# A change to a kernel

A Trainium2 kernel in Tile. Each change is traced through the code before it is run; then its result is given, and at the end why.

## The inputs

From the reference program:

~~~python
kernel_name = 'mk_sandwich_d2_jaxref_r8_bb7b89'
~~~

The reference program's inputs, by name, type and shape:

~~~text
L0_attn_hidden_states: float32 [4, 512, 256]
L0_attn_in_proj_w: float32 [4640, 256]
L0_attn_z_bias: float32 [256]
L0_attn_conv_w: float32 [4352, 4]
L0_attn_conv_b: float32 [4352]
L0_attn_D: float32 [32]
L0_attn_out_proj_w: float32 [256, 256]
L0_attn_norm1_w: float32 [256]
L0_attn_norm2_w: float32 [256]
L0_attn_gate_w: float32 [1024, 256]
L0_attn_up_w: float32 [1024, 256]
L0_attn_down_w: float32 [256, 1024]
L0_ffn_w_router: float32 [256, 8]
L0_ffn_w_fc: float32 [8, 256, 256]
L0_ffn_w_proj: float32 [8, 256, 256]
L1_attn_in_proj_w: float32 [512, 256]
L1_attn_gate_proj_w: float32 [512, 256]
L1_attn_out_proj_w: float32 [256, 512]
L1_attn_conv_weight: float32 [512, 4]
L1_attn_conv_bias: float32 [512]
L1_attn_dt_w: float32 [8, 64]
L1_attn_dt_b: float32 [8]
L1_attn_A_log: float32 [8, 64]
L1_attn_B: float32 [8, 64]
L1_attn_C: float32 [8, 64]
L1_attn_D: float32 [8, 64]
L1_ffn_gate: float32 [8, 256]
L1_ffn_expert_bias: float32 [8]
L1_ffn_w1: float32 [8, 128, 256]
L1_ffn_w2: float32 [8, 256, 128]
L1_ffn_w3: float32 [8, 128, 256]
L1_ffn_shared_w1: float32 [128, 256]
L1_ffn_shared_w2: float32 [256, 128]
L1_ffn_shared_w3: float32 [128, 256]
~~~

## The kernel

This version passes the check below. Parts that the changes do not touch are left out, as marked.

~~~python
from contextlib import ExitStack
import concourse.bass as bass
import concourse.tile as tile
from concourse import mybir
from concourse.masks import make_identity
from concourse._compat import with_exitstack
F32 = mybir.dt.float32
BF16 = mybir.dt.bfloat16
I32 = mybir.dt.int32
AF = mybir.ActivationFunctionType
ALU = mybir.AluOpType
AX = mybir.AxisListType
PSUM = bass.MemoryType.PSUM
B, L, DM = 4, 512, 256
P = 128
NC = L // P
NH = 32
NG = 8
EPS = 1e-5
NT = 15
COLS = [
    ("norm1", 2), ("norm2", 2), ("zb", 2), ("cw", 34 * 4), ("cb", 34), ("D0", 2),
# ... lines 23 to 28 left out
NCOL = _o
# ... lines 30 to 56 left out
):
    nc = tc.nc
    V, S, G, T = nc.vector, nc.scalar, nc.gpsimd, nc.tensor
    base = ctx.enter_context(tc.tile_pool(name="base", bufs=1))
    small = ctx.enter_context(tc.tile_pool(name="small", bufs=2))
    wl = ctx.enter_context(tc.tile_pool(name="wl", bufs=1))
    shared = ctx.enter_context(tc.tile_pool(name="shared", bufs=1, space=PSUM))
    banks = [None]
    held = {"pj": 2, "dc": 2, "yA": 1, "yB": 1, "b": 2, "o": 1}
    def ps(tag, n=1):
        bufs = held[tag]
        pool = shared if tag == "dc" else banks[0]
        return pool.tile([P, n * 512], F32, tag=tag, name=f"ps_{tag}", bufs=bufs)
    xs = []
    for b in range(B):
        xt = base.tile([P, NC, DM], F32, tag=f"x{b}", name=f"x{b}")
        xs.append(xt)
    nc.sync.dma_start(out=xs[0], in_=x_in[0].rearrange("(c p) d -> p c d", p=P))
    col = base.tile([P, NCOL], F32, tag="col", name="col")
    nc.sync.dma_start(out=col, in_=cols)
    def cv(name, i=0):
        return col[:, OFF[name] + i : OFF[name] + i + 1]
    ident = base.tile([P, P], F32, tag="ident", name="ident")
    make_identity(nc, ident)
    nhalf = base.tile([P, NC], F32, tag="nhalf", name="nhalf")
    G.memset(nhalf, -0.5)
    rev = base.tile([P, 8], F32, tag="rev", name="rev")
    for i in range(8):
        G.memset(rev[:, i : i + 1], float(8 - i))
    def stats(src, s=""):
        st = small.tile([P, NC, 6], F32, tag="st" + s, name="st")
        mv = small.tile([P, NC, 2], F32, tag="mv" + s, name="mv")
        for c in range(NC):
            V.bn_stats(st[:, c, :], src[c] if isinstance(src, list) else src[:, c, :])
            V.bn_aggr(mv[:, c, :], st[:, c, :])
        return mv
    def rsqrt(src, tag):
        ve = small.tile([P, NC], F32, tag=tag + "e", name=tag + "e")
        V.tensor_scalar_add(ve, src, EPS)
        r = small.tile([P, NC], F32, tag=tag, name=tag)
        G.tensor_tensor(r, ve, nhalf, ALU.pow)
        return r
    def norm_to(dst, src, mv, r, c):
        V.tensor_scalar(dst, src, mv[:, c, 0:1], r[:, c : c + 1], ALU.subtract, ALU.mult)
    def transposed(dst, tiles, scale=None, bank="pj"):
        both = ps(bank, 2) if bank == "dc" else None
        for k in range(2):
            p = ps(bank) if both is None else both[:, k * L : (k + 1) * L]
            for c in range(NC):
                T.transpose(p[:, c * P : (c + 1) * P], tiles[c][:, k * P : (k + 1) * P], ident)
            if scale is None:
                S.copy(dst[:, k, :], p)
            else:
                S.activation(dst[:, k, :], p, AF.Copy, scale=scale(k))
    def layernorm(b, s, xn):
        mv = stats(xs[b], s)
        r = rsqrt(mv[:, :, 1], "rs" + s)
        nm = small.tile([P, NC], F32, tag="nm" + s, name="nm")
        V.scalar_tensor_tensor(nm, mv[:, :, 0], -1.0, r, ALU.mult, ALU.mult)
        for c in range(NC):
            S.activation(xn[:, c, :], xs[b][:, c, :], AF.Identity, bias=nm[:, c : c + 1], scale=r[:, c : c + 1])
    def turned(xT, xn, bank):
        transposed(xT, [xn[:, c, :] for c in range(NC)], None, bank)
    taken = [None] * B
    def add_layernorm(b, parts, s, last=False):
        mv = stats(parts, s)
        r = rsqrt(mv[:, :, 1], "rs" + s)
        off = small.tile([P, NC], F32, tag=f"off{b}", name="off")
        V.tensor_tensor(off, mv[:, :, 0], r, ALU.mult)
        if taken[b] is not None:
            V.tensor_tensor(off, off, taken[b], ALU.add)
        taken[b] = off
        if last:
            V.tensor_scalar_mul(off, off, -1.0)
        for c in range(NC):
            x = xs[b][:, c, :]
            V.scalar_tensor_tensor(x, parts[c], r[:, c : c + 1], x, ALU.mult, ALU.add)
            if last:
                S.activation(x, x, AF.Identity, bias=off[:, c : c + 1])
    def quarters(banks2):
        return [banks2[c // 2][:, (c % 2) * DM : (c % 2 + 1) * DM] for c in range(NC)]
    def conv(dst, p, w, bias):
        S.activation(dst, p, AF.Identity, bias=bias, scale=w(3))
        for s in (1, 2, 3):
            V.scalar_tensor_tensor(dst[:, s:], p[:, : L - s], w(3 - s), dst[:, s:], ALU.mult, ALU.add)
    def log1p_exp(u, e, z, bias=None):
        if bias is None:
            S.activation(e, z, AF.Abs)
        else:
            S.activation(e, z, AF.Abs, bias=bias)
        S.activation(e, e, AF.Exp, scale=-1.0)
        V.tensor_scalar_add(u, e, 1.0)
        V.scalar_tensor_tensor(e, u, -1.0, e, ALU.add, ALU.subtract)
        S.activation(u, u, AF.Ln)
        V.tensor_tensor(u, u, e, ALU.subtract)
    def top1(l, pool, tag):
        shape = [P, NC, 8]
        m = pool.tile([P, NC], F32, tag=tag + "m", name=tag + "m")
        V.tensor_reduce(m, l, AX.X, ALU.max)
        r = pool.tile(shape, F32, tag=tag + "r", name=tag + "r")
        V.tensor_tensor(r, l, m.unsqueeze(2).to_broadcast(shape), ALU.is_equal)
        V.tensor_tensor(r, r, rev.unsqueeze(1).to_broadcast(shape), ALU.mult)
        q = pool.tile([P, NC], F32, tag=tag + "q", name=tag + "q")
        V.tensor_reduce(q, r, AX.X, ALU.max)
        V.tensor_tensor(r, r, q.unsqueeze(2).to_broadcast(shape), ALU.is_equal)
        return m, r
    def top2(l, pool):
        m1, o1 = top1(l, pool, "ta")
        l2 = pool.tile([P, NC, 8], F32, tag="tl", name="tl")
        V.scalar_tensor_tensor(l2, o1, -3e38, l, ALU.mult, ALU.add)
        m2, o2 = top1(l2, pool, "tb")
        return m1, o1, m2, o2
    def router(xT, w, bank):
        p = ps(bank, 2 if bank == "dc" else 1)
        lg = p[:, : NC * 8].rearrange("p (c e) -> p c e", e=8)
        for c in range(NC):
            for k in range(2):
                T.matmul(lg[:, c, :], xT[:, k, c * P : (c + 1) * P], w[:, k, :], start=(k == 0), stop=(k == 1))
        return lg
    def by_row(wt, bank, tag):
        p = ps(bank, 2 if bank == "dc" else 1)
        for c in range(NC):
            T.transpose(p[:8, c * P : (c + 1) * P], wt[:, c, :], ident)
        wT = wk.tile([8, L], F32, tag="row", name=tag, bufs=1)
        S.copy(wT, p[:8, :L])
        d = dram.tile([8, L], F32, tag=tag, name=tag, bufs=2)
        nc.sync.dma_start(out=d, in_=wT)
        return d
    def on_all(d, e, tag, bufs):
        t = wk.tile([P, L], F32, tag=tag, name=tag, bufs=bufs)
        nc.sync.dma_start(out=t, in_=d[e : e + 1, :].to_broadcast([P, L]))
        return t
    def rows(pt):
        return pt.rearrange("p (c d) -> p c d", d=DM)
    wst = ctx.enter_context(tc.tile_pool(name="wst", bufs=1))
    dram = ctx.enter_context(tc.tile_pool(name="dram", bufs=1, space=bass.MemoryType.DRAM))
    XD = [dram.tile([L, DM], F32, tag=f"XD{i}", name=f"XD{i}") for i in range(2)]
    YS = [dram.tile([2 * L + P, DM], F32, tag=f"YS{i}", name=f"YS{i}") for i in range(2)]
    h1s = [None] * B
    def normed(b, v, vT):
        h1 = h1s[b]
        mv = stats(h1, "a")
        q = small.tile([P, NC], F32, tag="q", name="q")
        V.tensor_tensor(q, mv[:, :, 0], mv[:, :, 0], ALU.mult)
        V.tensor_tensor(q, q, mv[:, :, 1], ALU.add)
        r = rsqrt(q, "rsa")
        for c in range(NC):
            S.activation(v[:, c, :], h1[:, c, :], AF.Copy, scale=r[:, c : c + 1])
        yield 0.0, 2.6, 4.0
        transposed(vT, [v[:, c, :] for c in range(NC)], lambda k: cv("norm2", k), "dc")
        yield 1.0, 0.0, 1.8
    def feed_forward(b):
        h1 = h1s[b]
        v = wl.tile([P, NC, DM], F32, tag="v", name="v", bufs=1)
        vT = wl.tile([P, 2, L], F32, tag="vT", name="vT", bufs=1)
        yield from normed(b, v, vT)
        for half in range(2):
            hs, wds = [], []
            for f in range(half * 4, half * 4 + 4):
                we = wst.tile([P, 8, P], F32, tag="wx", name="wf", bufs=5)
                nc.sync.dma_start(out=we[:, 0:2, :], in_=w_gate[:, :, f * P : (f + 1) * P])
                nc.sync.dma_start(out=we[:, 2:4, :], in_=w_up[:, :, f * P : (f + 1) * P])
                wd = we[:, 4:6, :].rearrange("p a c -> p (a c)")
                nc.sync.dma_start(out=wd, in_=w_down[:, f, :])
                gu = ps("dc", 2)
                gp, up = gu[:, :L], gu[:, L:]
                for i, p in enumerate((gp, up)):
                    for k in range(2):
                        T.matmul(p, we[:, i * 2 + k, :], vT[:, k, :], start=(k == 0), stop=(k == 1))
                th = wl.tile([P, L], F32, tag="th", name="th", bufs=2)
                S.activation(th, gp, AF.Tanh, scale=0.5)
                V.scalar_tensor_tensor(th, th, 1.0, gp, ALU.add, ALU.mult)
                hT = wl.tile([P, L], F32, tag="hT", name="hT", bufs=5)
                V.scalar_tensor_tensor(hT, th, 0.5, up, ALU.mult, ALU.mult)
                hs.append(hT)
                wds.append(wd)
                yield 3.44, 1.5, 0.0
            for c2 in range(2):
                acc = ps("dc", 2)[:, :L]
                for i in range(2):
                    c = c2 * 2 + i
                    for f in range(4):
                        T.matmul(acc[:, i * DM : (i + 1) * DM], hs[f][:, c * P : (c + 1) * P], wds[f],
                                 start=(f == 0), stop=(f == 3))
                h = h1[:, c2 * 2 : c2 * 2 + 2, :]
                V.tensor_tensor(h, h, rows(acc), ALU.add)
                yield 3.44, 0.7, 0.0
        yield 0.0, 0.0, 0.5
        add_layernorm(b, [h1[:, c, :] for c in range(NC)], "a")
        yield 0.0, 4.5, 2.0
    def experts0(b):
        layernorm(b, "a", h1s[b])
        nc.sync.dma_start(out=XD[b % 2].rearrange("(c p) d -> p c d", p=P), in_=h1s[b])
        yield 0.0, 4.2, 2.0
        xT = wl.tile([P, 2, L], F32, tag="vT", name="xT0", bufs=1)
        turned(xT, h1s[b], "dc")
        yield 1.0, 0.0, 1.8
        lg = small.tile([P, NC, 8], F32, tag="lg", name="lg")
        V.tensor_copy(lg, router(xT, wr, "dc"))
        yield 1.8, 0.3, 0.0
        m1, o1, m2, o2 = top2(lg, small)
        hot = small.tile([P, NC, 8], BF16, tag="hot", name="hot", bufs=1)
        V.tensor_tensor(hot, o1, o2, ALU.add)
        yield 0.0, 3.4, 0.3
        p = ps("dc", 2)
        rank = p[:, 0:32].rearrange("p (c e) -> p c e", e=8)
        for c in range(NC):
# ... lines 264 to 268 left out
        full = small.tile([P, 8, 4], F32, tag="full", name="full", bufs=1)
        V.tensor_tensor(full, p[:, 32:40].unsqueeze(2).to_broadcast([P, 8, 4]),
                        steps.unsqueeze(1).to_broadcast([P, 8, 4]), ALU.is_gt)
        nt = small.tile([P, 8], F32, tag="nt", name="nt", bufs=1)
        V.tensor_reduce(nt, full, AX.X, ALU.add)
        ends = small.tile([P, 8], F32, tag="ends", name="ends", bufs=1)
        V.tensor_tensor_scan(ends, one8, nt, 0.0, ALU.mult, ALU.add)
        V.tensor_tensor(nt, ends, nt, ALU.subtract)
        pl = small.tile([P, NC, 8], F32, tag="pl", name="pl", bufs=1)
        V.scalar_tensor_tensor(pl, nt.unsqueeze(1).to_broadcast([P, NC, 8]), float(P), rank, ALU.mult, ALU.add)
        pr = small.tile([P, 2, NC, 8], F32, tag="pr", name="pr", bufs=1)
        V.tensor_tensor(pr[:, 0], o1, pl, ALU.mult)
        V.tensor_tensor(pr[:, 1], o2, pl, ALU.mult)
        at = small.tile([P, 2, NC], F32, tag="at", name="at", bufs=1)
        V.tensor_reduce(at, pr, AX.X, ALU.add)
        place = small.tile([P, 2 * NC], I32, tag="place", name="place", bufs=1)
        V.tensor_copy(place, at.rearrange("p s c -> p (s c)"))
        yield 1.0, 2.2, 0.3
        part = small.tile([P, 2, 2 * NC], I32, tag="part", name="part", bufs=1)
        V.tensor_scalar(part[:, 0], place, P - 1, None, ALU.bitwise_and)
        V.tensor_scalar(part[:, 1], place, 7, None, ALU.arith_shift_right)
        partf = small.tile([P, 2, 2 * NC], F32, tag="partf", name="partf", bufs=1)
        V.tensor_copy(partf, part)
        spot = wl.tile([P, 2 * NC, P], BF16, tag="th", name="spot", bufs=2)
        V.tensor_tensor(spot, partf[:, 0].unsqueeze(2).to_broadcast([P, 2 * NC, P]),
                        lane.unsqueeze(1).to_broadcast([P, 2 * NC, P]), ALU.is_equal)
        tl = small.tile([P, 2 * NC, NT], F32, tag="tl15", name="tl15", bufs=1)
        V.tensor_tensor(tl, partf[:, 1].unsqueeze(2).to_broadcast([P, 2 * NC, NT]),
                        lane[:, :NT].unsqueeze(1).to_broadcast([P, 2 * NC, NT]), ALU.is_equal)
        tk = small.tile([P, 2 * NC, 2, NT], BF16, tag="tk", name="tk", bufs=1)
        V.tensor_scalar(tk[:, :, 0, :], tl, mine, None, ALU.mult)
        V.tensor_tensor(tk[:, :, 1, :], tl, below.unsqueeze(2).to_broadcast([P, 2 * NC, NT]), ALU.mult)
        p = ps("dc", 2)
        for j in range(2 * NC):
            T.matmul(p[:, : 2 * NT], spot[:, j, :], tk[:, j].rearrange("p a t -> p (a t)"),
                     start=(j == 0), stop=(j == 2 * NC - 1))
        tok = small.tile([P, 2, NT], F32, tag="tok", name="tok", bufs=1)
        V.tensor_copy(tok.rearrange("p a t -> p (a t)"), p[:, : 2 * NT])
        row = small.tile([P, NT], I32, tag="dest", name="row", bufs=1)
        V.tensor_scalar(tok[:, 1], tok[:, 1], 8.0, float(P), ALU.add, ALU.mult)
        V.tensor_tensor(row, tok[:, 1], tok[:, 0], ALU.add)
        token = small.tile([P, NT], I32, tag="token", name="token", bufs=1)
        V.tensor_scalar(token, row, L - 1, None, ALU.bitwise_and)
        yield 0.6, 2.8, 0.3
        ended = small.tile([P, NT, 8], F32, tag="ended", name="ended", bufs=1)
        V.tensor_tensor(ended, lane[:, :NT].unsqueeze(2).to_broadcast([P, NT, 8]),
                        ends.unsqueeze(1).to_broadcast([P, NT, 8]), ALU.is_ge)
        ex = small.tile([P, NT], F32, tag="ex", name="ex", bufs=1)
        V.tensor_reduce(ex, ended, AX.X, ALU.add)
        V.tensor_scalar(ex, ex, 7.0, float(P), ALU.min, ALU.mult)
        wrow = small.tile([P, NT], I32, tag="wrow", name="wrow", bufs=1)
        V.tensor_scalar(wrow, ex, mine, None, ALU.add)
        V.tensor_tensor(m2, m2, m1, ALU.subtract)
        p2 = small.tile([P, NC], F32, tag="e", name="e", bufs=1)
        S.activation(p2, m2, AF.Exp)
        p1 = small.tile([P, NC], F32, tag="p1", name="p1", bufs=1)
        V.tensor_scalar_add(p1, p2, 1.0)
        V.reciprocal(p1, p1)
        V.tensor_tensor(p2, p2, p1, ALU.mult)
        x, y = XD[b % 2], YS[b % 2]
        ws, xr, hx = {}, {}, {}
        def fetch(t):
            if t < NT:
                xr[t] = wl.tile([P, DM], F32, tag="xr", name="xr", bufs=5)
                G.indirect_dma_start(out=xr[t], out_offset=None, in_=x,
                                     in_offset=bass.IndirectOffsetOnAxis(ap=token[:, t : t + 1], axis=0))
                ws[t] = wst.tile([P, 4 * DM], F32, tag="wx", name="wx", bufs=5)
                G.indirect_dma_start(out=ws[t], out_offset=None, in_=w_exp,
                                     in_offset=bass.IndirectOffsetOnAxis(ap=wrow[:, t : t + 1], axis=0))
        def three(t):
            p = ps("dc", 2)
            if t + 2 < NT:
                for k in range(2):
                    T.transpose(p[:, k * P : (k + 1) * P], xr[t + 2][:, k * P : (k + 1) * P], ident)
                hx[t + 2] = wl.tile([P, L], F32, tag="hT", name="hx", bufs=5)
                S.copy(hx[t + 2][:, : 2 * P], p[:, : 2 * P])
            if 0 <= t + 1 < NT:
                w, h = ws[t + 1], hx[t + 1]
                for d in range(2):
                    for k in range(2):
                        T.matmul(p[:, L + d * P : L + (d + 1) * P], w[:, k * DM + d * P : k * DM + (d + 1) * P],
                                 h[:, k * P : (k + 1) * P], start=(k == 0), stop=(k == 1))
                h = h[:, 2 * P :]
                S.activation(h, p[:, L : L + 2 * P], AF.Relu)
                V.tensor_tensor(h, h, h, ALU.mult)
            if t >= 0:
                w, h = ws[t], hx[t]
                for d in range(2):
                    T.matmul(p[:, 2 * P : 2 * P + DM], h[:, (2 + d) * P : (3 + d) * P],
                             w[:, (2 + d) * DM : (3 + d) * DM], start=(d == 0), stop=(d == 1))
                yr = wl.tile([P, L], F32, tag="th", name="yr", bufs=2)
                S.copy(yr[:, :DM], p[:, 2 * P : 2 * P + DM])
                G.indirect_dma_start(out=y, out_offset=bass.IndirectOffsetOnAxis(ap=row[:, t : t + 1], axis=0),
                                     in_=yr[:, :DM], in_offset=None)
        for t in range(3):
            fetch(t)
        yield 0.0, 0.0, 5.5
        for t in range(-2, NT):
            three(t)
            fetch(t + 3 if t >= 0 else NT)
            yield (0.3, 1.5, 2.4)[min(t + 2, 2)], 0.4, 0.0
        yield 0.0, 0.0, 5.0
        rsb = h1s[b]
        yg = wl.tile([P, NC, DM], F32, tag="v", name="yg", bufs=1)
        for i in range(2):
            nc.sync.dma_start(out=(rsb, yg)[i], in_=y[i * L : (i + 1) * L, :].rearrange("(c p) d -> p c d", p=P))
        yield 0.0, 0.0, 6.0
        for c in range(NC):
            S.activation(rsb[:, c, :], rsb[:, c, :], AF.Copy, scale=p1[:, c : c + 1])
            V.scalar_tensor_tensor(rsb[:, c, :], yg[:, c, :], p2[:, c : c + 1], rsb[:, c, :], ALU.mult, ALU.add)
        add_layernorm(b, [rsb[:, c, :] for c in range(NC)], "a")
        yield 0.0, 6.2, 2.5
    def layer0(b):
        yield from feed_forward(b)
        yield from experts0(b)
    with ExitStack() as c1:
        w0 = c1.enter_context(tc.tile_pool(name="w0", bufs=1))
        wk = c1.enter_context(tc.tile_pool(name="wk0", bufs=1))
        banks[0] = c1.enter_context(tc.tile_pool(name="psum0", bufs=1, space=PSUM))
        win = w0.tile([P, 2, 544], F32, tag="win", name="win")
        nc.sync.dma_start(out=win[:, :, :512], in_=w_in[:, :, :512])
        nc.sync.dma_start(out=win[:, :, 512:], in_=w_in[:, :, 4608:])
        for b in range(1, B):
            nc.scalar.dma_start(out=xs[b], in_=x_in[b].rearrange("(c p) d -> p c d", p=P))
        def load_group(g):
            t = w0.tile([P, 2, 2, 2 * P], F32, tag="wg", name="wg", bufs=2)
            for i in range(2):
                o = 512 + i * 2048 + g * 256
                nc.sync.dma_start(out=t[:, i], in_=w_in[:, :, o : o + 256])
            return t
        wgs = [load_group(0), load_group(1)]
        wo = w0.tile([P, 2, DM], F32, tag="wo", name="wo")
        nc.sync.dma_start(out=wo, in_=w_out)
        wr = base.tile([P, 2, 8], F32, tag="wr", name="wr")
        nc.sync.dma_start(out=wr, in_=w_router)
        earlier = base.tile([P, P], BF16, tag="earlier", name="earlier")
        G.memset(earlier, 1.0)
        G.affine_select(out=earlier, in_=earlier, compare_op=ALU.is_gt, fill=0.0, base=0,
                        pattern=[[1, P]], channel_multiplier=-1)
        all1 = base.tile([P, P], BF16, tag="all1", name="all1")
        G.memset(all1, 1.0)
        one8 = base.tile([P, 8], F32, tag="one8", name="one8")
        G.memset(one8, 1.0)
        count = wk.tile([P, P + 1], I32, tag="rest", name="count", bufs=1)
        G.iota(count[:, :P], pattern=[[1, P]], base=0, channel_multiplier=0)
        G.iota(count[:, P:], pattern=[[1, 1]], base=0, channel_multiplier=1)
        lane = base.tile([P, P], F32, tag="lane", name="lane")
        G.tensor_copy(lane, count[:, :P])
        mine = base.tile([P, 1], F32, tag="mine", name="mine")
        G.tensor_copy(mine, count[:, P:])
        below = base.tile([P, 8], F32, tag="below", name="below")
        G.tensor_scalar_add(below, lane[:, :8], -8.0)
        steps = base.tile([P, 4], F32, tag="steps", name="steps")
        G.tensor_scalar_mul(steps, lane[:, :4], float(P))
        tri_u = w0.tile([P, P], F32, tag="tri_u", name="tri_u")
        G.memset(tri_u, 1.0)
        G.affine_select(out=tri_u, in_=tri_u, compare_op=ALU.is_ge, fill=0.0, base=0,
                        pattern=[[1, P]], channel_multiplier=-1)
        tri_s = w0.tile([P, P], F32, tag="tri_s", name="tri_s")
        G.memset(tri_s, 1.0)
        G.affine_select(out=tri_s, in_=tri_s, compare_op=ALU.is_gt, fill=0.0, base=0,
                        pattern=[[-1, P]], channel_multiplier=1)
        ones = w0.tile([P, P], F32, tag="ones", name="ones")
        G.memset(ones, 1.0)
        bdm = w0.tile([P, 4, 8], F32, tag="bdm", name="bdm")
# ... lines 434 to 437 left out
        pen = w0.tile([P, P], F32, tag="pen", name="pen")
        G.memset(pen, 1.0)
        part = w0.tile([P, 2], F32, tag="part", name="part")
# ... lines 441 to 452 left out
        named = w0.tile([P, 16], F32, tag="named", name="named")
# ... lines 454 to 459 left out
        for k in range(2):
            z = w0.tile([P, 8, P], BF16, tag=f"St{k}", name=f"St{k}")
# ... lines 462 to 464 left out
        alP = w0.tile([P, NC, P], F32, tag="alP", name="alP")
# ... lines 466 to 472 left out
        selE = w0.tile([P, 2, P], BF16, tag="selE", name="selE")
# ... lines 474 to 482 left out
        for k in range(2):
            z = w0.tile([P, NC, 4, 4, 32], F32, tag=f"xz{k}", name=f"xz{k}")
# ... lines 485 to 487 left out
        for m in range(4):
            z = w0.tile([P, 3, 4, 32], F32, tag=f"Hz{m}", name=f"Hz{m}")
# ... lines 490 to 492 left out
        for k in range(2):
            z = w0.tile([P, 4, 4, 8, 3], F32, tag=f"eA{k}", name=f"eA{k}")
            G.memset(z, 0.0)
            eA.append(z)
        def proj(uT, w):
            p = ps("pj")
            for k in range(2):
                T.matmul(p, w[:, k, :], uT[:, k, :], start=(k == 0), stop=(k == 1))
            return p
        class Batch:
            pass
        class Side:
            def __init__(self, gens, share):
                self.gens, self.share = list(gens), share
                self.now = self.used = self.ready = 0.0
            def go(self, us, done):
                self.now += us
                self.used = max(self.used - us * self.share, -6.0)
                while self.gens and self.gens[0][0] < done and self.used <= 0.0 and self.ready <= self.now:
                    step = next(self.gens[0][1], None)
                    if step is None:
                        self.gens.pop(0)
                        continue
                    self.now += step[0]
                    self.used += step[0]
                    self.ready = self.now + (step[1] + step[2] if step[2] else 0.0)
        def second(t, k):
            for o in (0, 64):
                for i in range(3):
                    r0 = o + i * 16 + k * 8
                    for c in range(NC):
                        r = o + 48 + i * NC + c
                        nc.sync.dma_start(out=St[k][r : r + 1, :, :], in_=t.Mv[r0 : r0 + 8, c * P : (c + 1) * P])
            for c in (1, 2):
                G.tensor_copy(eA[k][:, :, :, :, c].rearrange("p m q d -> p q m d"),
                              t.ee[:, 2, c, k * 16 : (k + 1) * 16].rearrange("p (q m) -> p q m", m=4)
                              .unsqueeze(3).to_broadcast([P, 4, 4, 8]))
            p = proj(t.uT, win[:, :, 256 + k * P : 256 + (k + 1) * P])
            xcT = wk.tile([P, L], F32, tag="xcT", name="xcT", bufs=3)
            conv(xcT, p, lambda i: cv("cw", k * 4 + i), cv("cb", k))
            t.xcT.append(xcT)
            yield
            p = ps("pj")
            T.matmul(p, selE[:, k, :], t.Mv, start=True, stop=True)
            ebT = wk.tile([P, L], F32, tag="ebT", name="ebT", bufs=2)
            S.activation(ebT, p, AF.Exp)
            t.ebT.append(ebT)
            zT = wk.tile([P, L], F32, tag="zT", name="zT", bufs=2)
            S.activation(zT, proj(t.uT, win[:, :, k * P : (k + 1) * P]), AF.Silu, bias=cv("zb", k))
            t.zT.append(zT)
            yield
            p = ps("pj")
            for c in range(NC):
                T.transpose(p[:, c * P : (c + 1) * P], xcT[:, c * P : (c + 1) * P], ident)
            xd = wk.tile([P, 3, 16, 8], F32, tag="xd", name="xd", bufs=2)
            V.tensor_tensor(xd, p[:, : 3 * P].rearrange("p (c h e) -> p c h e", h=16, e=8),
                            t.ee[:, 1, 0:3, k * 16 : (k + 1) * 16].unsqueeze(3).to_broadcast([P, 3, 16, 8]), ALU.mult)
            t.xd.append(xd)
            for m in range(4):
                S.copy(xz[k][:, :, :, m, m * 8 : (m + 1) * 8].rearrange("p c q d -> p (c q) d"),
                       p.rearrange("p (a m d) -> p a m d", m=4, d=8)[:, :, m, :])
            yield
        def first(t):
            x = xs[t.b]
            h0 = h1s[t.b] = base.tile([P, NC, DM], F32, tag="h", name="h", bufs=3)
            mv = stats(x)
            r = rsqrt(mv[:, :, 1], "rs")
            q = small.tile([P, NC], F32, tag="q", name="q")
# ... lines 561 to 565 left out
            for c in range(NC):
                u = wk.tile([P, DM], F32, tag="u", name="u", bufs=4)
# ... lines 568 to 570 left out
            uT = wk.tile([P, 2, L], F32, tag="uT", name="uT", bufs=2)
# ... lines 572 to 581 left out
            dt = wk.tile([P, NC * NH], F32, tag="dt", name="dt", bufs=1)
            V.tensor_copy(dt, p[:, : NC * NH])
            yield
            l1p = wk.tile([P, NC * NH], F32, tag="l1p", name="l1p", bufs=1)
            log1p_exp(l1p, wk.tile([P, NC * NH], F32, tag="spe", name="spe", bufs=1), dt)
            al = wk.tile([P, NC, NH], F32, tag="al", name="al", bufs=1)
# ... lines 588 to 599 left out
            ee = wk.tile([P, 3, NC, NH], F32, tag="ee", name="ee", bufs=1)
# ... lines 601 to 606 left out
            rest = wk.tile([P, L], F32, tag="rest", name="rest", bufs=1)
            hi = wk.tile([P, L], BF16, tag="hi", name="hi", bufs=2)
            V.tensor_copy(hi, p)
            V.scalar_tensor_tensor(rest, hi, part[:, 0:1], p, ALU.mult, ALU.add)
            hi = wk.tile([P, L], BF16, tag="hi", name="hi2", bufs=2)
            V.tensor_copy(hi, rest)
            Mv = wk.tile([P, L], BF16, tag="Mv", name="Mv", bufs=2)
# ... lines 614 to 620 left out
        def load_pair(uT, wg, pr, pair):
            for i, tag in enumerate(("BT", "CT")):
                t = wk.tile([P, L], F32, tag=tag, name=tag, bufs=4)
# ... lines 624 to 631 left out
            pair.bt = wk.tile([P, 3, P], F32, tag="bt", name="bt", bufs=3)
            S.copy(pair.bt.rearrange("p c d -> p (c d)"), p[:, : 3 * P])
            yield
        def scores(t, k, pair, of, scs):
            df = ps("dc", 2)
# ... lines 637 to 639 left out
            sc = wk.tile([P, 2 * L], F32, tag="sc", name="sc", bufs=3)
            S.activation(sc, df, AF.Exp)
            yield
            cb = ps("dc", 2)
# ... lines 644 to 654 left out
        def states(t, k, m, pairs):
# ... lines 656 to 662 left out
            H = wk.tile([P, 4, 8, 3], F32, tag="H", name="H", bufs=2)
# ... lines 664 to 667 left out
        def batch(b):
            t = Batch()
            t.b = b
            return t
        t = batch(0)
        for _ in first(t):
# ... lines 674 to 680 left out
        side = Side([(b, layer0(b)) for b in range(B - 1)], 0.62)
        for b in range(B):
            ahead = batch(b + 1) if b + 1 < B else None
            aside = second(t, 1)
            for g, (k, m) in enumerate(order):
# ... lines 686 to 734 left out
                if g >= 3 and ahead:
                    if g == 3:
                        aside = first(ahead)
                    for _ in range(2):
                        next(aside, None)
                    side.go(2.5, b)
            h0 = h1s[b]
            side.go(1.0, b)
            for c2 in range(2):
                p = ps("pj")
                for i in range(2):
                    c = c2 * 2 + i
                    for k in range(2):
                        T.matmul(p[:, i * DM : (i + 1) * DM], t.xcT[k][:, c * P : (c + 1) * P], wo[:, k, :],
                                 start=(k == 0), stop=(k == 1))
                V.tensor_tensor(h0[:, c2 * 2 : c2 * 2 + 2, :], h0[:, c2 * 2 : c2 * 2 + 2, :], rows(p), ALU.add)
            side.go(2.0, b + 1)
            t = ahead
    w2 = ctx.enter_context(tc.tile_pool(name="w2", bufs=1))
    wk = ctx.enter_context(tc.tile_pool(name="wk2", bufs=1))
    banks[0] = ctx.enter_context(tc.tile_pool(name="psum", bufs=1, space=PSUM))
    def weight(src, tag, dt=F32):
        t = w2.tile(list(src.shape), dt, tag=tag, name=tag)
        (nc.sync if dt == F32 else nc.gpsimd).dma_start(out=t, in_=src)
        return t
    w1i = weight(w1_in, "w1i")
# ... lines 761 to 772 left out
    An = w2.tile([P, 4], F32, tag="An", name="An")
    S.activation(An, col[:, OFF["alog"] : OFF["alog"] + 4], AF.Exp)
    V.tensor_scalar_mul(An, An, -1.0)
    BC = w2.tile([P, 4], F32, tag="BC", name="BC")
    V.tensor_tensor(BC, col[:, OFF["B1"] : OFF["B1"] + 4], col[:, OFF["C1"] : OFF["C1"] + 4], ALU.mult)
    D1 = w2.tile([P, 4], F32, tag="D1", name="D1")
    V.tensor_scalar_mul(BC, BC, 0.5)
    V.tensor_scalar_mul(D1, col[:, OFF["D1"] : OFF["D1"] + 4], 0.5)
    def last_feed_forward(b):
        h1 = h1s[b]
        v = wl.tile([P, NC, DM], F32, tag="v", name="v", bufs=1)
        vT = wk.tile([P, 2, L], F32, tag="vTf", name="vT", bufs=1)
        yield from normed(b, v, vT)
        acc = ps("o", 2)
        pend = []
        for f in range(9):
            if f < 8:
                we = wk.tile([P, 6, P], F32, tag="wf", name="wf", bufs=2)
                nc.sync.dma_start(out=we[:, 0:2, :], in_=w_gate[:, :, f * P : (f + 1) * P])
                nc.sync.dma_start(out=we[:, 2:4, :], in_=w_up[:, :, f * P : (f + 1) * P])
                wd = we[:, 4:6, :].rearrange("p a c -> p (a c)")
                nc.sync.dma_start(out=wd, in_=w_down[:, f, :])
                gu = ps("dc", 2)
                gp, up = gu[:, :L], gu[:, L:]
                for i, p in enumerate((gp, up)):
                    for k in range(2):
                        T.matmul(p, we[:, i * 2 + k, :], vT[:, k, :], start=(k == 0), stop=(k == 1))
                h = wk.tile([P, L], F32, tag="hf", name="hf", bufs=3)
                S.activation(h, gp, AF.Tanh, scale=0.5)
                V.scalar_tensor_tensor(h, h, 1.0, gp, ALU.add, ALU.mult)
                V.scalar_tensor_tensor(h, h, 0.5, up, ALU.mult, ALU.mult)
                pend.append((h, wd))
            if f > 0:
                h, wd = pend.pop(0)
                for c in range(NC):
                    T.matmul(acc[:, c * DM : (c + 1) * DM], h[:, c * P : (c + 1) * P], wd,
                             start=(f == 1 and c % 2 == 0), stop=(f == 8 and c % 2 == 1), skip_group_check=True)
            yield 3.44 * (f < 8) + 1.72 * (f > 0), 1.5, 0.0
        V.tensor_tensor(h1, h1, rows(acc), ALU.add)
        add_layernorm(b, [h1[:, c, :] for c in range(NC)], "a")
        yield 0.0, 6.0, 2.0
    def mixer1_in(b, t):
        xn = wk.tile([P, NC, DM], F32, tag="xn", name="xn", bufs=2)
        layernorm(b, "m", xn)
        yield 0.0, 2.8, 4.0
        xT = wk.tile([P, 2, L], F32, tag="xTb", name="xT1", bufs=1)
        turned(xT, xn, "b")
        yield 1.0, 0.0, 1.8
        t.X = X = wk.tile([P, 4, L], F32, tag="X", name="X", bufs=2)
        for m in range(4):
            p = ps("b")
            for k in range(2):
                T.matmul(p, w1i[:, k, m * P : (m + 1) * P], xT[:, k, :], start=(k == 0), stop=(k == 1))
            conv(X[:, m, :], p, lambda t, m=m: cv("cw1", m * 4 + t), cv("cb1", m))
            S.activation(X[:, m, :], X[:, m, :], AF.Silu)
            yield 1.72, 2.3, 0.0
        t.Gt = Gt = wk.tile([P, 4, L], F32, tag="Gt", name="Gt", bufs=1)
        for m in range(4):
            p = ps("b")
            for k in range(2):
                T.matmul(p, w1g[:, k, m * P : (m + 1) * P], xT[:, k, :], start=(k == 0), stop=(k == 1))
            S.activation(Gt[:, m, :], p, AF.Tanh, scale=0.5)
            yield 1.72, 0.0, 0.0
        dp = ps("b")[:, : NC * 8].rearrange("p (c h) -> p c h", h=8)
        for c in range(NC):
            for m in range(4):
                T.matmul(dp[:, c, :], X[:, m, c * P : (c + 1) * P], dtw[:, m, :], start=(m == 0), stop=(m == 3))
        z = small.tile([P, NC, 8], F32, tag="dtz", name="dtz")
        V.tensor_tensor(z, dp, dtb.unsqueeze(1).to_broadcast([P, NC, 8]), ALU.add)
        dts = small.tile([P, NC, 8], F32, tag="dts", name="dts")
        log1p_exp(dts, small.tile([P, NC, 8], F32, tag="dte", name="dte"), z)
        V.scalar_tensor_tensor(dts, z, 0.0, dts, ALU.max, ALU.add)
        yield 3.44, 1.0, 3.6
        t.dD = by_row(dts, "b", "dD")
        yield 0.5, 0.0, 9.0
    def mixer1_out(b, t):
        X, Gt = t.X, t.Gt
        outs = ps("o", 2)
        a = wk.tile([P, 4, L], F32, tag="db", name="db", bufs=1)
# ... lines 852 to 855 left out
        for m in range(4):
            s = wk.tile([P, L], F32, tag="uu", name="uu", bufs=2)
# ... lines 858 to 866 left out
            for c in range(NC):
                T.matmul(outs[:, c * DM : (c + 1) * DM], Gt[:, m, c * P : (c + 1) * P], w1o[:, m, :],
                         start=(m == 0 and c % 2 == 0), stop=(m == 3 and c % 2 == 1), skip_group_check=True)
            yield 1.72, 0.0, 0.0
        yield 0.0, 0.0, 0.5
        add_layernorm(b, [outs[:, c * DM : (c + 1) * DM] for c in range(NC)], "o")
        yield 0.0, 4.8, 2.0
    def experts1_in(b, t):
        xn = wk.tile([P, NC, DM], F32, tag="xn", name="xn", bufs=2)
        layernorm(b, "e", xn)
        yield 0.0, 2.8, 4.0
        t.xT = xT = wk.tile([P, 2, L], F32, tag="xTe", name="xT2", bufs=2)
        turned(xT, xn, "dc")
        yield 1.0, 0.0, 1.8
        sc = small.tile([P, NC, 8], F32, tag="lg1", name="sg")
        S.activation(sc, router(xT, fg, "dc"), AF.Tanh, scale=0.5)
        V.tensor_scalar(sc, sc, 0.5, 0.5, ALU.mult, ALU.add)
        sel = small.tile([P, NC, 8], F32, tag="sel", name="sel")
        V.tensor_tensor(sel, sc, fb.unsqueeze(1).to_broadcast([P, NC, 8]), ALU.add)
        _, o1, _, o2 = top2(sel, small)
        V.tensor_tensor(o1, o1, o2, ALU.add)
        V.tensor_tensor(o1, o1, sc, ALU.mult)
        yield 1.8, 4.5, 1.0
        t.wT = by_row(o1, "dc", "wD")
        yield 0.5, 0.0, 0.0
        t.hs = wk.tile([P, L], F32, tag="hs", name="hs", bufs=1)
        gated(t.hs, sw1, sw3, xT)
        yield 3.44, 0.7, 8.0
    def gated(dst, w1, w3, rhs):
        gu = ps("dc", 2)
        gp, up = gu[:, :L], gu[:, L:]
        for p, w in ((gp, w1), (up, w3)):
            for k in range(2):
                T.matmul(p, w[:, k, :], rhs[:, k, :], start=(k == 0), stop=(k == 1))
        sg = wk.tile([P, L], F32, tag="s2b", name="sg", bufs=1)
        S.activation(sg, gp, AF.Silu)
        V.tensor_tensor(dst, sg, up, ALU.mult)
    def experts1_out(b, t):
        xT, wT, hs = t.xT, t.wT, t.hs
        he = wk.tile([P, 8, L], BF16, tag="he", name="he", bufs=1)
        xbs = {}
        def scaled(e):
            if e < 8:
                wb = on_all(wT, e, "wbb", 2)
                xbs[e] = wk.tile([P, 2, L], BF16, tag="xb", name="xb", bufs=2)
                (V if e % 3 == 0 else G).tensor_tensor(xbs[e], xT, wb.unsqueeze(1).to_broadcast([P, 2, L]), ALU.mult)
# ... lines 913 to 919 left out
        yield 0.0, 0.0, 1.5
        outs = ps("dc", 2)
        for c in range(NC):
            o = outs[:, c * DM : (c + 1) * DM]
            T.matmul(o, hs[:, c * P : (c + 1) * P], sw2, start=True, stop=False)
            for e in range(8):
                T.matmul(o, he[:, e, c * P : (c + 1) * P], fw2[:, e, :], start=False, stop=(e == 7))
        yield 5.2, 0.0, 0.5
        add_layernorm(b, [outs[:, c * DM : (c + 1) * DM] for c in range(NC)], "f", last=True)
        nc.sync.dma_start(out=out[b].rearrange("(c p) d -> p c d", p=P), in_=xs[b])
        yield 0.0, 6.0, 0.0
    class Held:
        pass
    held1 = [Held() for _ in range(B)]
    todo = dict(side.gens)
    stages = [lambda b: last_feed_forward(b) if b == B - 1 else iter(()),
              lambda b: experts0(b) if b == B - 1 else todo.get(b, iter(()))]
    stages += [lambda b, f=f: f(b, held1[b]) for f in (mixer1_in, mixer1_out, experts1_in, experts1_out)]
    N = len(stages)
    left = [[0.0] * N for _ in range(B)]
    lanes = [[0, None, 0.0] for _ in stages]
    lanes[1][2] = max(side.ready - side.now, 0.0)
    pe = dve = 0.0
    while any(l[0] < B for l in lanes):
        ready = []
        for n, (b, gen, at) in enumerate(lanes):
            if b < B and (gen or n == 0 or lanes[n - 1][0] > b):
                at = at if gen or n == 0 else max(at, left[b][n - 1])
                ready.append((at, (b + 0.1 * n if n > 1 else n - 2.0), n))
        now = [r for r in ready if r[0] <= pe] or [min(ready)]
        at, _, n = min(now, key=lambda r: r[1])
        l = lanes[n]
        if l[1] is None:
            l[1] = stages[n](l[0])
        step = next(l[1], None)
        if step is None:
            left[l[0]][n] = l[2]
            l[0], l[1] = l[0] + 1, None
            continue
        if step[0]:
            pe = max(pe, at) + step[0]
            at = pe
        if step[1]:
            dve = max(dve, at - step[0]) + step[1]
            at = max(at, dve if step[2] else dve - 4.0)
        l[2] = at + step[2]
def _arranged(i):
    import numpy as np
    def f(n):
        return np.asarray(i[n])
    def kt(w, k):
        return np.ascontiguousarray(w.reshape(k, P, -1).transpose(1, 0, 2))
    def cols(v):
        return v.reshape(-1, P).T
# ... lines 974 to 993 left out
        axis=1,
# ... lines 995 to 1027 left out
def kernel(**inputs):
# ... lines 1029 to 1035 left out
    for name, a in _arranged(inputs).items():
        a = _np.ascontiguousarray(a)
        arrays[f"in_{name}_dram"] = a
        args.append(nc.dram_tensor(f"in_{name}_dram", a.shape, _mybir.dt.from_np(a.dtype), kind="ExternalInput").ap())
    o = nc.dram_tensor("out_0_dram", (B, L, DM), _mybir.dt.float32, kind="ExternalOutput").ap()
# ... lines 1041 to 1045 left out
~~~

## The check

Each version is built for the chip and then run in the instruction-level simulator with its race detector on. The run must end, and the outputs must be finite and agree with the reference within bounds. A version can fail by a data race, a semaphore race, a deadlock, NaN or inf, wrong values, a read of memory that it has not written, or a refusal by the build. The simulator fills memory that was never written with NaN and refuses most reads of bytes that still belong to an earlier tile. Tile gives a tile its slot at its first write; tiles of one tag take their slots in the order in which the code first writes them, while other ready work may be reordered; a deadlock over slots is found when the kernel is built. The race detector takes semaphore waits and drains, with what follows from them, as order. Queue order serves between TensorE's matmuls and transposes, except in the row-tile case below; on another engine it does not order a compute instruction's write after an earlier compute instruction's read, whatever the distance. It also counts as data races, when nothing orders them, two engines on one PSUM bank and 32-partition quadrant, reads included; two matmuls from different row tiles of one tiling mode into one bank and quadrant; and two Pool instructions in which different Q7 cores both read or both write the same 16 partitions, the cores being counted from each operand's start partition. A wait on an engine's compute instruction covers its earlier compute instructions. Most reads of SBUF or PSUM bytes last written under another tensor's name are refused, padding included.

## Change 1, to the kernel above

~~~diff
--- before.py
+++ after.py
@@ -160,11 +160,11 @@
         V.tensor_reduce(q, r, AX.X, ALU.max)
         V.tensor_tensor(r, r, q.unsqueeze(2).to_broadcast(shape), ALU.is_equal)
         return m, r
-    def top2(l, pool):
-        m1, o1 = top1(l, pool, "ta")
-        l2 = pool.tile([P, NC, 8], F32, tag="tl", name="tl")
+    def top2(l, pool, s):
+        m1, o1 = top1(l, pool, "ta" + s)
+        l2 = pool.tile([P, NC, 8], F32, tag="tl" + s, name="tl")
         V.scalar_tensor_tensor(l2, o1, -3e38, l, ALU.mult, ALU.add)
-        m2, o2 = top1(l2, pool, "tb")
+        m2, o2 = top1(l2, pool, "tb" + s)
         return m1, o1, m2, o2
     def router(xT, w, bank):
         p = ps(bank, 2 if bank == "dc" else 1)
@@ -191,7 +191,7 @@
     wst = ctx.enter_context(tc.tile_pool(name="wst", bufs=1))
     dram = ctx.enter_context(tc.tile_pool(name="dram", bufs=1, space=bass.MemoryType.DRAM))
     XD = [dram.tile([L, DM], F32, tag=f"XD{i}", name=f"XD{i}") for i in range(2)]
-    YS = [dram.tile([2 * L + P, DM], F32, tag=f"YS{i}", name=f"YS{i}") for i in range(2)]
+    YS = [dram.tile([NT * P, DM], F32, tag=f"YS{i}", name=f"YS{i}") for i in range(2)]
     h1s = [None] * B
     def normed(b, v, vT):
         h1 = h1s[b]
@@ -254,7 +254,7 @@
         lg = small.tile([P, NC, 8], F32, tag="lg", name="lg")
         V.tensor_copy(lg, router(xT, wr, "dc"))
         yield 1.8, 0.3, 0.0
-        m1, o1, m2, o2 = top2(lg, small)
+        m1, o1, m2, o2 = top2(lg, small, "a")
         hot = small.tile([P, NC, 8], BF16, tag="hot", name="hot", bufs=1)
         V.tensor_tensor(hot, o1, o2, ALU.add)
         yield 0.0, 3.4, 0.3
@@ -297,18 +297,17 @@
                         lane[:, :NT].unsqueeze(1).to_broadcast([P, 2 * NC, NT]), ALU.is_equal)
         tk = small.tile([P, 2 * NC, 2, NT], BF16, tag="tk", name="tk", bufs=1)
         V.tensor_scalar(tk[:, :, 0, :], tl, mine, None, ALU.mult)
-        V.tensor_tensor(tk[:, :, 1, :], tl, below.unsqueeze(2).to_broadcast([P, 2 * NC, NT]), ALU.mult)
+        V.tensor_tensor(tk[:, :, 1, :].rearrange("p (s c) t -> p s c t", c=NC),
+                        tl.rearrange("p (s c) t -> p s c t", c=NC),
+                        lane[:, :NC].unsqueeze(1).unsqueeze(3).to_broadcast([P, 2, NC, NT]), ALU.mult)
         p = ps("dc", 2)
         for j in range(2 * NC):
             T.matmul(p[:, : 2 * NT], spot[:, j, :], tk[:, j].rearrange("p a t -> p (a t)"),
                      start=(j == 0), stop=(j == 2 * NC - 1))
         tok = small.tile([P, 2, NT], F32, tag="tok", name="tok", bufs=1)
         V.tensor_copy(tok.rearrange("p a t -> p (a t)"), p[:, : 2 * NT])
-        row = small.tile([P, NT], I32, tag="dest", name="row", bufs=1)
-        V.tensor_scalar(tok[:, 1], tok[:, 1], 8.0, float(P), ALU.add, ALU.mult)
-        V.tensor_tensor(row, tok[:, 1], tok[:, 0], ALU.add)
         token = small.tile([P, NT], I32, tag="token", name="token", bufs=1)
-        V.tensor_scalar(token, row, L - 1, None, ALU.bitwise_and)
+        V.scalar_tensor_tensor(token, tok[:, 1], float(P), tok[:, 0], ALU.mult, ALU.add)
         yield 0.6, 2.8, 0.3
         ended = small.tile([P, NT, 8], F32, tag="ended", name="ended", bufs=1)
         V.tensor_tensor(ended, lane[:, :NT].unsqueeze(2).to_broadcast([P, NT, 8]),
@@ -358,8 +357,7 @@
                              w[:, (2 + d) * DM : (3 + d) * DM], start=(d == 0), stop=(d == 1))
                 yr = wl.tile([P, L], F32, tag="th", name="yr", bufs=2)
                 S.copy(yr[:, :DM], p[:, 2 * P : 2 * P + DM])
-                G.indirect_dma_start(out=y, out_offset=bass.IndirectOffsetOnAxis(ap=row[:, t : t + 1], axis=0),
-                                     in_=yr[:, :DM], in_offset=None)
+                nc.scalar.dma_start(out=y[t * P : (t + 1) * P, :], in_=yr[:, :DM])
         for t in range(3):
             fetch(t)
         yield 0.0, 0.0, 5.5
@@ -367,12 +365,15 @@
             three(t)
             fetch(t + 3 if t >= 0 else NT)
             yield (0.3, 1.5, 2.4)[min(t + 2, 2)], 0.4, 0.0
-        yield 0.0, 0.0, 5.0
+        yield 0.0, 0.0, 10.0
         rsb = h1s[b]
         yg = wl.tile([P, NC, DM], F32, tag="v", name="yg", bufs=1)
-        for i in range(2):
-            nc.sync.dma_start(out=(rsb, yg)[i], in_=y[i * L : (i + 1) * L, :].rearrange("(c p) d -> p c d", p=P))
-        yield 0.0, 0.0, 6.0
+        for c in range(NC):
+            for i in range(2):
+                j = i * NC + c
+                G.indirect_dma_start(out=(rsb, yg)[i][:, c, :], out_offset=None, in_=y,
+                                     in_offset=bass.IndirectOffsetOnAxis(ap=place[:, j : j + 1], axis=0))
+        yield 0.0, 0.0, 11.0
         for c in range(NC):
             S.activation(rsb[:, c, :], rsb[:, c, :], AF.Copy, scale=p1[:, c : c + 1])
             V.scalar_tensor_tensor(rsb[:, c, :], yg[:, c, :], p2[:, c : c + 1], rsb[:, c, :], ALU.mult, ALU.add)
@@ -380,7 +381,8 @@
         yield 0.0, 6.2, 2.5
     def layer0(b):
         yield from feed_forward(b)
-        yield from experts0(b)
+        if b < 2:
+            yield from experts0(b)
     with ExitStack() as c1:
         w0 = c1.enter_context(tc.tile_pool(name="w0", bufs=1))
         wk = c1.enter_context(tc.tile_pool(name="wk0", bufs=1))
@@ -416,8 +418,6 @@
         G.tensor_copy(lane, count[:, :P])
         mine = base.tile([P, 1], F32, tag="mine", name="mine")
         G.tensor_copy(mine, count[:, P:])
-        below = base.tile([P, 8], F32, tag="below", name="below")
-        G.tensor_scalar_add(below, lane[:, :8], -8.0)
         steps = base.tile([P, 4], F32, tag="steps", name="steps")
         G.tensor_scalar_mul(steps, lane[:, :4], float(P))
         tri_u = w0.tile([P, P], F32, tag="tri_u", name="tri_u")
@@ -516,6 +516,10 @@
                     self.now += step[0]
                     self.used += step[0]
                     self.ready = self.now + (step[1] + step[2] if step[2] else 0.0)
+            def finish(self):
+                for _, gen in self.gens:
+                    for _ in gen:
+                        pass
         def second(t, k):
             for o in (0, 64):
                 for i in range(3):
@@ -750,6 +754,7 @@
                 V.tensor_tensor(h0[:, c2 * 2 : c2 * 2 + 2, :], h0[:, c2 * 2 : c2 * 2 + 2, :], rows(p), ALU.add)
             side.go(2.0, b + 1)
             t = ahead
+        side.finish()
     w2 = ctx.enter_context(tc.tile_pool(name="w2", bufs=1))
     wk = ctx.enter_context(tc.tile_pool(name="wk2", bufs=1))
     banks[0] = ctx.enter_context(tc.tile_pool(name="psum", bufs=1, space=PSUM))
@@ -811,6 +816,61 @@
         V.tensor_tensor(h1, h1, rows(acc), ALU.add)
         add_layernorm(b, [h1[:, c, :] for c in range(NC)], "a")
         yield 0.0, 6.0, 2.0
+    def experts0_all(b):
+        xn = h1s[b]
+        layernorm(b, "a", xn)
+        yield 0.0, 2.8, 4.0
+        xT = wl.tile([P, 2, L], F32, tag="vT", name="xT0", bufs=1)
+        turned(xT, xn, "dc")
+        yield 1.0, 0.0, 1.8
+        lg = small.tile([P, NC, 8], F32, tag="lg", name="lg")
+        V.tensor_copy(lg, router(xT, wr, "dc"))
+        yield 1.8, 0.3, 0.0
+        m1, o1, m2, o2 = top2(lg, small, "a")
+        V.tensor_tensor(m2, m2, m1, ALU.subtract)
+        p2 = small.tile([P, NC], F32, tag="e", name="e", bufs=1)
+        S.activation(p2, m2, AF.Exp)
+        p1 = small.tile([P, NC], F32, tag="p1", name="p1", bufs=1)
+        V.tensor_scalar_add(p1, p2, 1.0)
+        V.reciprocal(p1, p1)
+        V.tensor_tensor(p2, p2, p1, ALU.mult)
+        for o, p in ((o1, p1), (o2, p2)):
+            V.tensor_tensor(o, o, p.unsqueeze(2).to_broadcast([P, NC, 8]), ALU.mult)
+        V.tensor_tensor(o1, o1, o2, ALU.add)
+        yield 0.0, 5.0, 0.3
+        wT = by_row(o1, "dc", "w0D")
+        yield 0.5, 0.0, 0.0
+        for pair in range(4):
+            hs = []
+            for e in (2 * pair, 2 * pair + 1):
+                w = wst.tile([P, 4 * DM], F32, tag="wx", name="wx", bufs=5)
+                nc.sync.dma_start(out=w, in_=w_exp[e * P : (e + 1) * P, :])
+                wb = wl.tile([P, L], F32, tag="th", name="wb", bufs=2)
+                nc.sync.dma_start(out=wb, in_=wT[e : e + 1, :].to_broadcast([P, L]))
+                up = ps("dc", 2)
+                for d in range(2):
+                    p = up[:, d * L : (d + 1) * L]
+                    for k in range(2):
+                        T.matmul(p, w[:, k * DM + d * P : k * DM + (d + 1) * P], xT[:, k, :],
+                                 start=(k == 0), stop=(k == 1))
+                    h = wl.tile([P, L], F32, tag="hT", name="h0", bufs=5)
+                    S.activation(h, p, AF.Relu)
+                    V.tensor_tensor(h, h, h, ALU.mult)
+                    G.tensor_tensor(h, h, wb, ALU.mult)
+                    hs.append((h, w[:, (2 + d) * DM : (3 + d) * DM]))
+                yield 3.44, 1.5, 0.0
+            acc = ps("dc", 2)
+            for c in range(NC):
+                for i, (h, w) in enumerate(hs):
+                    T.matmul(acc[:, c * DM : (c + 1) * DM], h[:, c * P : (c + 1) * P], w, start=(i == 0), stop=(i == 3))
+            if pair == 0:
+                S.copy(xn, rows(acc))
+            else:
+                V.tensor_tensor(xn, xn, rows(acc), ALU.add)
+            yield 6.9, 1.2, 0.0
+        yield 0.0, 0.0, 1.0
+        add_layernorm(b, [xn[:, c, :] for c in range(NC)], "a")
+        yield 0.0, 4.5, 2.0
     def mixer1_in(b, t):
         xn = wk.tile([P, NC, DM], F32, tag="xn", name="xn", bufs=2)
         layernorm(b, "m", xn)
@@ -825,7 +885,7 @@
                 T.matmul(p, w1i[:, k, m * P : (m + 1) * P], xT[:, k, :], start=(k == 0), stop=(k == 1))
             conv(X[:, m, :], p, lambda t, m=m: cv("cw1", m * 4 + t), cv("cb1", m))
             S.activation(X[:, m, :], X[:, m, :], AF.Silu)
-            yield 1.72, 2.3, 0.0
+            yield 1.72, 2.3, 0.0, (3 if m == 3 else 0)
         t.Gt = Gt = wk.tile([P, 4, L], F32, tag="Gt", name="Gt", bufs=1)
         for m in range(4):
             p = ps("b")
@@ -883,12 +943,12 @@
         V.tensor_scalar(sc, sc, 0.5, 0.5, ALU.mult, ALU.add)
         sel = small.tile([P, NC, 8], F32, tag="sel", name="sel")
         V.tensor_tensor(sel, sc, fb.unsqueeze(1).to_broadcast([P, NC, 8]), ALU.add)
-        _, o1, _, o2 = top2(sel, small)
+        _, o1, _, o2 = top2(sel, small, "e")
         V.tensor_tensor(o1, o1, o2, ALU.add)
         V.tensor_tensor(o1, o1, sc, ALU.mult)
         yield 1.8, 4.5, 1.0
         t.wT = by_row(o1, "dc", "wD")
-        yield 0.5, 0.0, 0.0
+        yield 0.5, 0.0, 0.0, 5
         t.hs = wk.tile([P, L], F32, tag="hs", name="hs", bufs=1)
         gated(t.hs, sw1, sw3, xT)
         yield 3.44, 0.7, 8.0
@@ -931,21 +991,21 @@
     class Held:
         pass
     held1 = [Held() for _ in range(B)]
-    todo = dict(side.gens)
     stages = [lambda b: last_feed_forward(b) if b == B - 1 else iter(()),
-              lambda b: experts0(b) if b == B - 1 else todo.get(b, iter(()))]
+              lambda b: iter(()) if b < 2 else experts0_all(b)]
     stages += [lambda b, f=f: f(b, held1[b]) for f in (mixer1_in, mixer1_out, experts1_in, experts1_out)]
     N = len(stages)
     left = [[0.0] * N for _ in range(B)]
-    lanes = [[0, None, 0.0] for _ in stages]
-    lanes[1][2] = max(side.ready - side.now, 0.0)
+    lanes = [[0, None, 0.0, 0] for _ in stages]
     pe = dve = 0.0
     while any(l[0] < B for l in lanes):
         ready = []
-        for n, (b, gen, at) in enumerate(lanes):
+        for n, (b, gen, at, need) in enumerate(lanes):
+            if n == 3 and lanes[0][0] < B or need and lanes[need][0] < b:
+                continue
             if b < B and (gen or n == 0 or lanes[n - 1][0] > b):
                 at = at if gen or n == 0 else max(at, left[b][n - 1])
-                ready.append((at, (b + 0.1 * n if n > 1 else n - 2.0), n))
+                ready.append((at, ((-2 if b == B - 1 else -1 if n < 2 else b) + 0.1 * n), n))
         now = [r for r in ready if r[0] <= pe] or [min(ready)]
         at, _, n = min(now, key=lambda r: r[1])
         l = lanes[n]
@@ -963,6 +1023,7 @@
             dve = max(dve, at - step[0]) + step[1]
             at = max(at, dve if step[2] else dve - 4.0)
         l[2] = at + step[2]
+        l[3] = step[3] if len(step) > 3 else 0
 def _arranged(i):
     import numpy as np
     def f(n):
~~~

### Trace

1. Inventory in diff order.
- `top2` takes a suffix: `small` tags "taa*", "tba*", "tla" and "tae*", "tbe*", "tle".
- `YS` goes from 1152 to `NT * P` = 1920 rows.
- `tk[:, :, 1, :]` takes chunk numbers from `lane[:, :NC]`; `row` and the mask go, and `token` is one scalar_tensor_tensor.
- `three` writes `y[t * P : (t + 1) * P, :]` from the scalar queue.
- The return is eight gathers through `place`; two yields lengthen.
- `layer0` runs `experts0` only for b < 2; `below` goes; `Side.finish` is added and called inside `c1`.
- `experts0_all` is new: tags "vT", "wx", "th", "hT", "dc", "row", "w0D".
- The lane scheduler gains a fourth field `need`, a rule for lane 3, and new priorities.

2. Suffixed tags. Does a name collide? "ta"+"a" gives "taam", "taar", "taaq"; "tl"+"a" gives "tla", against the existing "tl15". None coincides. Growth: r and l2 are 128 B, m and q at most 32 B each when padded. One extra set is (192*2 + 128)*2 = 1024 B, less "dest" and "below". The total cannot be formed, because the pools are partly left out; growth is small.

3. Row numbering. Is `place` always below 1920? Counts sum to 1024 over 8 experts, so the number of tiles is at most 8 + 7 = 15 = NT. `nt` after the subtraction is the first tile, times 128, plus rank. The largest place is 14*128 + 127 = 1919. In range.

4. `token`. For j = s*4 + c, the new operand is `tl` times c. `spot` is one-hot over `place & 127`, so row l of the matmul receives p in `tok[:, 0]` and c in `tok[:, 1]`. Token = c*128 + p; for j = 6, p = 5 that is 2*128 + 5 = 261, and the old formula gave (6*128 + 5) & 511 = 261. An unused slot gives 0, a valid row of `XD`. The operand shape [P, 2, 4, 15] has three free dimensions, as the printed `xd` multiply [P, 3, 16, 8] on the same engine has. Integers up to 127 are exact in BF16. Values close.

5. Do the gathers read unwritten `y`? `three(t)` for t = -2 and -1 writes nothing; t = 0 writes rows 0 to 127, t = 7 rows 896 to 1023, t = 14 rows 1792 to 1919. All 1920 rows are written, padding slots included, with finite numbers, since `ex` is clamped by `ALU.min` to 7 and `wrow` stays within 1024 rows. The result for entry j, partition p lies at row `place[p, j]`, which is what `place[:, j : j + 1]` names.

6. Order of those DMAs. The Trainium skill's DMA page says that queues do not order a read after a write; only the completion semaphore does. `y` is one DRAM tile, written by `nc.scalar.dma_start(out=y[...])` and then named whole in `in_=y`, so the tracked dependency reaches all fifteen writers. `yr` is written by `S.copy` and read by the DMA from the same engine; that too is a tracked read. `place` has bufs=1 and now lives to the gathers. The next `place` comes from `experts0(1)`, which `Side` starts only after generator 0 is popped. Closed.

7. `rsb` is `h1s[b]`: its former readers, the `XD` store and `turned`, come earlier in code. The eight gathers cover c = 0..3 of both `rsb` and `yg`, so every byte is written before the `AF.Copy`.

8. Tag "h" has bufs=3 and four batches. Is `h1s[0]` finished before `first` of batch 3 writes the fourth tile, now that the side's waits total 10 us more? That `first` starts at b = 2, at the end of g = 3, so `layer0(0)` has all of batch 1 and four groups more. Its PE cost is about 85 us, needing about 137 us of main time at share 0.62. The group body holding other `side.go` calls is left out, so the margin cannot be counted. Nothing printed shows an overrun, and the added wait is small beside that span. This stays an open risk.

9. `finish`. For (2, gen) it drains feed_forward(2) and no experts; for 0 and 1 whatever remains. It runs after the b loop, so `h1s[2]` carries its output projection, and before `c1` closes. These generators use `wl`, `wst`, `small`, `shared`, `dram`, which outlive `c1`.

10. `experts0_all` arithmetic. `o1*p1 + o2*p2` gives a gate per expert; `by_row` stores [8, L] with column c*128 + p, matching `xT`. Each `w` is rows e*128 to e*128 + 127 of `w_exp`, the rows `wrow` would gather. The slices k*DM + d*P and (2 + d)*DM equal those in `three`. Relu, square, gate, down-projection is linear in the gate, so the sum equals `rsb*p1 + yg*p2`.

11. Its PSUM. `up` has one bank per d; `acc` spans two banks, with c = 0, 1 in the first. c is the outer loop, so group 0 is complete at i = 3 before start at c = 1 clears the bank's bits. The Trainium skill's PSUM page makes only open groups vulnerable. Pair 0 writes `xn` by `S.copy`, pairs 1 to 3 add. `xn`'s last earlier readers are the transposes of `turned`. In the pair loop Pool touches only `h` and `wb` in SBUF.

12. Its slots. Per pair: two "wx" of 5, two "th" of 2, four "hT" of 5. At pair 1 the second "hT" needs pair 0's first, whose last reader is pair 0's acc matmul, earlier in code. "vT" has one slot and lives through the stage; after `finish` only lane 1 uses it, since `last_feed_forward` has "vTf", "wf", "hf". "row" is consumed in one step. No circular wait appears.

13. Does `min(ready)` meet an empty list? Lane 0 is never held. Lane 3 waits for lane 0 only, so the single "o" slot is not wanted while `acc` is open. Lane 2 at b = 1 after X waits for lane 3 to reach 1; lane 3 at 0 can run, since lane 2 has passed 0. Lane 4 at b waits for lane 5 to reach b, and lane 5 at b - 1 has its producer done. Every last yield has length 3, so `l[3]` ends at 0. No empty list.

14. Do the new priorities, with batch 3 first, overrun slots? Lane 2 at b = 3 has already passed b = 2's gate, hence lane 3 is at 2 or later: X holds 2 and 3 in two slots; Gt(3) waits for lane 3 at 3. Lane 4: xTe and wD hold b - 1 and b, and `hs` is written only after lane 5 reaches b. "xn" is held once by lane 2 and once by lane 4, two slots.

15. Weighing. No certain fault was found. The riskiest new access is the gather from `y`, closed by the full cover of rows 0 to 1919 and the tracked whole-tile read. What remains is the hidden pacing of step 8, which would show as a slot deadlock, and about 1 KiB of growth against an unseen total. A pass is forecast.

Verdict before the run: it passes the check (chance of passing: 78 in 100).

### Result

The version passed the check. It also gave the right result on a Trainium2 chip.

## Why change 1 passed

A near version deadlocked:

~~~text
DeadlockException: Deadlock detected!
Tile hs_8961 (needed by I-8969, InstTensorTensor from kernel.py::963) is waiting for a slot of tag 'hs' (without tag= or offset=, a tile's tag is its name) of pool 'wk2' (bufs=1); all of that tag's slots are held by hs_8771.
Tile ps_dc_8982 (needed by I-8983, InstMatmult from kernel.py::960) is waiting for a slot of tag 'dc' of pool 'shared' (bufs=2); all of that tag's slots are held by ps_dc_8962, ps_dc_8970.
Tile sg_8975 (needed by I-8976, InstActivation from kernel.py::962) is waiting for a slot of tag 's2b' of pool 'wk2' (bufs=1); all of that tag's slots are held by sg_8967.
[cut]
~~~

From that version to this one:

~~~diff
--- before.py
+++ after.py
@@ -886,5 +886,5 @@
             conv(X[:, m, :], p, lambda t, m=m: cv("cw1", m * 4 + t), cv("cb1", m))
             S.activation(X[:, m, :], X[:, m, :], AF.Silu)
-            yield 1.72, 2.3, 0.0
+            yield 1.72, 2.3, 0.0, (3 if m == 3 else 0)
         t.Gt = Gt = wk.tile([P, 4, L], F32, tag="Gt", name="Gt", bufs=1)
         for m in range(4):
@@ -949,5 +949,5 @@
         yield 1.8, 4.5, 1.0
         t.wT = by_row(o1, "dc", "wD")
-        yield 0.5, 0.0, 0.0
+        yield 0.5, 0.0, 0.0, 5
         t.hs = wk.tile([P, L], F32, tag="hs", name="hs", bufs=1)
         gated(t.hs, sw1, sw3, xT)
@@ -997,10 +997,10 @@
     N = len(stages)
     left = [[0.0] * N for _ in range(B)]
-    lanes = [[0, None, 0.0] for _ in stages]
+    lanes = [[0, None, 0.0, 0] for _ in stages]
     pe = dve = 0.0
     while any(l[0] < B for l in lanes):
         ready = []
-        for n, (b, gen, at) in enumerate(lanes):
-            if n == 3 and lanes[0][0] < B:
+        for n, (b, gen, at, need) in enumerate(lanes):
+            if n == 3 and lanes[0][0] < B or need and lanes[need][0] < b:
                 continue
             if b < B and (gen or n == 0 or lanes[n - 1][0] > b):
@@ -1024,4 +1024,5 @@
             at = max(at, dve if step[2] else dve - 4.0)
         l[2] = at + step[2]
+        l[3] = step[3] if len(step) > 3 else 0
 def _arranged(i):
     import numpy as np
~~~

The riskiest place is the one-slot tag `hs`. `min(now, key=lambda r: r[1])` with the new key ranks every lane of batch 3 first, at -2 + 0.1*n, so `experts1_in(3)` at -1.6 outranks `experts1_out(2)` at 2.5. The near version had nothing to stop `gated(t.hs, sw1, sw3, xT)` from being written before the earlier batch's `T.matmul(o, hs[...], sw2, ...)`.

Its message shows three blocked tiles of the cycle. I-8969 needs `hs_8961`, while `hs_8771` holds the only slot. I-8969, an InstTensorTensor that first writes an `hs` tile, is the multiply in `gated`, and by the numbering it would free `ps_dc_8962` and `sg_8967`; the next Silu, I-8976, waits for that `sg` slot, so `ps_dc_8970` stays held too. Both `dc` slots are then taken, and the readers of `hs_8771` write `outs = ps("dc", 2)`, which comes later in the same tag. Which batches these are is likely, not named.

The rule, from the check and the message: slots of a tag go in code order, so the holder's last reader must not depend on a later tile that has to wait for that holder's slot. `yield 0.5, 0.0, 0.0, 5`, stored in `l[3]` and tested by `lanes[need][0] < b`, holds lane 4 until `experts1_out` of the earlier batch is fully written. The similar wait on lane 3 guards `Gt`; the cut message does not show that tag.

The trace in hindsight. The forecast was right. Steps 13 and 14 decided it: "Lane 4 at b waits for lane 5 to reach b" and "`hs` is written only after lane 5 reaches b" describe the gate whose absence deadlocked the near version.

Step 15 put the weight elsewhere when it said "The riskiest new access is the gather from `y`": the near version failed over slots, on `hs`, which step 14 had closed.

Recounted and sound: 15 tiles, largest place 1919, token 261, 1024 B for one more set of `top2` tags, about 85 us and 137 us.

Step 8 rested on left-out `side.go` calls and step 2 on an unseen space total; the build settles both, since no slot deadlock and no lack of space appeared. Step 14 takes the readers of X and Gt in the partly left-out `mixer1_out` as ending with that stage.

To carry over. When a change reorders how generators of different batches are written, check for each one-slot tag that crosses a yield that the earlier batch's last reader is written before the next tile's first write. Include PSUM slots which that reader itself needs.
